# A change to a kernel

A Trainium2 kernel in raw Bass. Each change is traced through the code before it is run; then its result is given, and at the end why.

## The kernel

This version passes the check below. Parts that the changes do not touch are left out, as marked.

~~~python
from contextlib import ExitStack
import concourse.bass as bass
from concourse import mybir
F32 = mybir.dt.float32
F32R = mybir.dt.float32r
BF16 = mybir.dt.bfloat16
U16 = mybir.dt.uint16
U32 = mybir.dt.uint32
ALU = mybir.AluOpType
ACT = mybir.ActivationFunctionType
AX = mybir.AxisListType
P = 128
B, S, C = 32, 64, 256
TOK = B * S
NT = TOK // P
KC = C // P
HID = 704
NH, G, D = 16, 8, 128
HPG = NH // G
E, CAP, FF = 8, 64, 1024
# ... lines 21 to 27 left out
for _name, _n in (("w", KC), ("u", KC), ("ln_w", KC), ("ln_b", KC), ("sq", KC), ("sk", KC), ("sv", KC),
                  ("sqx", KC), ("qln_w", 1), ("qln_b", 1), ("kln_w", 1), ("kln_b", 1), ("qxln_w", 1),
                  ("qxln_b", 1), ("kxln_w", 1), ("kxln_b", 1), ("smooth", 2 * NH), ("b1", FF // P),
                  ("wq_s", 1), ("wk_s", 1), ("wv_s", 1), ("wqx_s", 1), ("proj_in", 1), ("proj_w", 1)):
    PARAM_COLS[_name] = (sum(n for _, n in PARAM_COLS.values()), _n)
N_PARAM = sum(n for _, n in PARAM_COLS.values())
# ... lines 34 to 39 stand in the diff
        ins.then_inc(self.sem, 1)
        self.n += 1
    def settle(self):
        self.eng.wait_ge(self.sem, self.base + self.n)
    def __call__(self, ins):
        self.mark(ins)
        self.settle()
def build_program(nc, x, ctxT, params, w1T, w3T, w2T, wqT, wkT, wvT, wqxT, wkvxT, wprojT, routerT,
                  fw1T, fw2T, fb2, out):
    ctx = ExitStack()
    with ctx:
        def sb(name, shape, dt=F32, stack=ctx):
            return stack.enter_context(nc.sbuf_tensor(name, shape, dt))
        def sem(name):
            return ctx.enter_context(nc.semaphore(name))
        x_res = sb("x_res", [P, NT, C])
        par = sb("par", [P, N_PARAM])
        ident = sb("ident", [P, P])
        ones = sb("ones", [P, P])
        stat6 = sb("stat6", [P, NT, 6])
        mean = sb("mean", [P, NT])
        var = sb("var", [P, NT])
        rstd = sb("rstd", [P, NT])
        st_a = sb("st_a", [P, NT])
        st_b = sb("st_b", [P, NT])
        st_c = sb("st_c", [P, NT])
        rs0 = sb("rs0", [P, NT])
        def col(name, i=0, n=1):
# ... lines 68 to 81 stand in the diff
    dve_chain(nc.vector.scalar_tensor_tensor(t, y0, -0.5, y0, ALU.mult, ALU.mult))
    dve_chain(nc.vector.tensor_tensor(t, t, v, ALU.mult))
    dve_chain(nc.vector.scalar_tensor_tensor(y, t, 1.5, y0, ALU.add, ALU.mult))
# ... lines 85 to 92 left out
    chain(nc.vector.tensor_scalar(k["mean"][:], c[:], 0.5, None, ALU.mult))
    nc.vector.scalar_tensor_tensor(k["var"][:], a[:], 0.25, b[:], ALU.mult, ALU.add).then_inc(var_ready, 1)
# ... lines 95 to 97 left out
    nc.scalar.activation(dst, tmp, ACT.Exp, scale=-0.5).then_inc(rs_ready, 1)
def wkv_stage(k, x, ctxT, params):
    nc, sem, x_res, col, ident = k["nc"], k["sem"], k["x_res"], k["col"], k["ident"]
# ... lines 101 to 103 left out
    with ExitStack() as own:
        def sb(name, shape, dt=F32):
            return own.enter_context(nc.sbuf_tensor(name, shape, dt))
        def psum(name, shape, dt=F32):
            return own.enter_context(nc.psum_tensor(name, shape, dt))
# ... lines 109 to 119 left out
        x_in = [sem(f"x_in{i}") for i in range(4)]
# ... lines 121 to 127 stand in the diff
        pq_ready, Apq_ready = sem("wkv_pq_ready"), sem("wkv_Apq_ready")
        den_ready, rcp_ready = sem("wkv_den_ready"), sem("wkv_rcp_ready")
        y_ready, yt_ready, x_added = sem("wkv_y_ready"), sem("wkv_yt_ready"), sem("wkv_x_added")
        with nc.Block() as block:
            @block.sync
            def _(sp):
                sp.dma_start(k["par"][:], params).then_inc(par_in, 16)
                xr = x.rearrange("(j p) c -> p j c", p=P)
                for i in range(4):
                    sp.dma_start(x_res[:, 4 * i:4 * i + 4, :], xr[:, 4 * i:4 * i + 4, :]).then_inc(x_in[i], 16)
# ... lines 138 to 141 left out
            def _(pool):
# ... lines 143 to 152 left out
                for c, (h, q) in enumerate(CHUNKS):
# ... lines 154 to 170 left out
                    nc.gpsimd.tensor_tensor(buf["Aq"][i][:], buf["A"][i][:], buf["q"][i][:, :, 0:S], ALU.mult
# ... lines 172 to 178 stand in the diff
                    chain.mark(nc.vector.bn_stats(k["stat6"][:, j, :], x_res[:, j, :]))
# ... lines 180 to 184 left out
                for j in range(NT):
                    nc.vector.tensor_scalar(z[:, j, :], x_res[:, j, :], k["mean"][:, j:j + 1],
                                            k["rstd"][:, j:j + 1], ALU.subtract, ALU.mult).then_inc(z_ready, 1)
# ... lines 188 to 244 left out
                for m in range(NT // 2):
                    dve.wait_ge(yt_ready, m + 1)
                    nc.vector.tensor_tensor(x_res[:, 2 * m:2 * m + 2, :], x_res[:, 2 * m:2 * m + 2, :],
                                            y_ps[m % 2][:].rearrange("p (j c) -> p j c", j=2), ALU.add
# ... lines 249 to 255 stand in the diff
                for n in range(2 * (NT // 4)):
                    h, g = divmod(n, NT // 4)
                    act.wait_ge(zT_ready, n + 1)
                    nc.scalar.activation(k65[:, h, 8 * g:8 * g + 8, 1:], zT_ps[n % 4][:].rearrange("p (b s) -> p b s", s=S),
                                         ACT.Copy).then_inc(k_ready, 1)
# ... lines 261 to 305 left out
def pipeline(eng, step, rounds, width, lag, peel_last=False, peel=1):
# ... lines 307 to 317 left out
class Unit:
    def __init__(self, i, o, width, rounds, back=0):
        static = isinstance(i, int)
        self.n = width * i + o - back
        self.o = (o - back) % width
        self.live = not static or 0 <= self.n < width * rounds
        self.static = static
    def count(self, per=1, more=0):
        return self.n * per + more
    def before(self, units, per=1):
        if self.static and self.n < units:
            return None
        return (self.n - units + 1) * per
# ... lines 331 to 337 stand in the diff
    BANK = 512
    HH = HID // 2
    WIDTH = 4
    ROUNDS = NT // WIDTH
    with ExitStack() as own:
        def sb(name, shape, dt=F32):
            return own.enter_context(nc.sbuf_tensor(name, shape, dt))
        def psum(name, shape, dt=F32):
            return own.enter_context(nc.psum_tensor(name, shape, dt))
# ... lines 347 to 349 left out
        w2q = sb("w2q", [P, HC, C], BF16)
        asum = sb("asum", [P, 4])
# ... lines 352 to 357 stand in the diff
        cur = [sb(f"tf_cur{i}", [P, 2]) for i in range(4)]
        xq = [sb(f"tf_xq{i}", [P, C], BF16) for i in range(2)]
        xqT = [sb(f"tf_xqT{i}", [P, C], BF16) for i in range(2)]
# ... lines 361 to 373 left out
        w13_in, w2_in = sem("w13_in"), sem("w2_in")
# ... lines 375 to 381 stand in the diff
        hq_ready, hT_ready, hqT_ready = sem("tf_hq_ready"), sem("tf_hT_ready"), sem("tf_hqT_ready")
        y_ready, x_added = sem("tf_y_ready"), sem("tf_x_added")
        with nc.Block() as block:
            @block.sync
            def _(sp):
                for raw, w in zip(raw13, (w1T, w3T)):
                    sp.dma_start(raw[:], w.rearrange("(h p) n -> p h n", p=P)).then_inc(w13_in, 16)
                full = (HC - 1) * P
# ... lines 390 to 402 stand in the diff
                dve_mean_var(k, chain, var_ready)
# ... lines 404 to 417 left out
                    chain.mark(nc.vector.tensor_scalar(z[:, j, :], x_res[:, j, :], k["mean"][:, j:j + 1],
                                                       k["rstd"][:, j:j + 1], ALU.subtract, ALU.mult))
# ... lines 420 to 483 left out
                        dve.wait_ge(hq_ready, mid.count(1, 1))
# ... lines 485 to 494 stand in the diff
                    if mid.live:
                        for c in range(2):
# ... lines 497 to 499 left out
                            nc.scalar.activation(gate[:, c * HH:(c + 1) * HH], h1_ps[c][:, 0:HH], ACT.Silu,
                                                 scale=cur[mid.o][:, 0:1]).then_inc(gate_ready, 1)
                    if late.live:
                        par = late.o % 2
# ... lines 504 to 568 left out
def ln_quant_stage(k, xq8):
    nc, sem, x_res, ident, col = k["nc"], k["sem"], k["x_res"], k["ident"], k["col"]
# ... lines 571 to 573 left out
    with ExitStack() as own:
        def sb(name, shape, dt=F32):
            return own.enter_context(nc.sbuf_tensor(name, shape, dt))
# ... lines 577 to 580 left out
        m = sb("lq_m", [P, 4 * KC, W], BF16)
# ... lines 582 to 594 stand in the diff
                    for j in range(NT):
                        chain.mark(nc.vector.bn_stats(k["stat6"][:, j, :], src[:, j, :]))
# ... lines 597 to 601 left out
                    for j in range(NT):
                        ins = nc.vector.tensor_scalar(z[:, j, :], src[:, j, :], k["mean"][:, j:j + 1],
# ... lines 604 to 610 left out
                for g in range(NG):
# ... lines 612 to 614 left out
                    nc.vector.memset(k["st"][1][:, 0:1], 0.0).then_inc(xq_ready, 1)
            @block.tensor
            def _(pe):
                for n in range(NG * KC):
# ... lines 619 to 622 left out
                    for j in range(GT):
                        last = nc.tensor.transpose(zT_ps[n % 4][:, j * P:(j + 1) * P],
                                                   z[:, GT * g + j, h * P:(h + 1) * P], ident[:])
# ... lines 626 to 632 stand in the diff
                              LN_BEFORE["quant"] + r + 1, chain, rs_ready)
                act.wait_ge(inv_ready, 1)
                for g in range(NG):
                    for h in range(KC):
                        n = g * KC + h
                        act.wait_ge(zT_ready, n + 1)
                        nc.scalar.activation(lnT[g % 2][:, h, :], zT_ps[n % 4][:], ACT.Identity, scale=col("ln_w", h),
                                             bias=col("ln_b", h)).then_inc(lnT_ready, 1)
# ... lines 641 to 643 left out
                    for q in range(4):
                        for h in range(KC):
# ... lines 646 to 652 stand in the diff
    GU = 2
    HU = GU * HPG
    UT = G // GU
    WIDTH = 2 * UT
    ROUNDS = NT // 2
# ... lines 658 to 664 stand in the diff
        def sb(nm, shape, dt=F32):
            return own.enter_context(nc.sbuf_tensor(f"{name}_{nm}", shape, dt))
        def psum(nm, shape, dt=F32):
# ... lines 668 to 683 stand in the diff
        pscale = sb("pscale", [P, 1])
        sq = sb("sq", [P, QW + KW])
# ... lines 686 to 696 left out
        bank_of = [j % 3 for j in range(2 * WIDTH - 1)] + [1]
        qT_ps = psum("qT_ps", [P, QW])
        kT_ps = psum("kT_ps", [P, KW])
# ... lines 700 to 709 stand in the diff
        qn_ready, kn_ready = sg("qn_ready"), sg("kn_ready")
        qT_ready, kT_ready = sg("qT_ready"), sg("kT_ready")
        sc_done, max_ready, exp_ready = sg("sc_done"), sg("max_ready"), sg("exp_ready")
        rsum_ready, pn_ready = sg("rsum_ready"), sg("pn_ready")
        pt_done, pT_ready, pv_done = sg("pt_done"), sg("pT_ready"), sg("pv_done")
# ... lines 715 to 748 stand in the diff
            return 2 * i + (o - back) // UT
# ... lines 750 to 758 left out
        with nc.Block() as block:
# ... lines 760 to 793 stand in the diff
                        nc.gpsimd.tensor_tensor(cat[out8.o % 2][:], tb[:], mb[:], ALU.subtract).then_inc(cat_ready, 1)
                    if soft.live:
# ... lines 796 to 798 left out
                        nc.gpsimd.tensor_tensor(
                            pn[:].rearrange("p (a t) -> p a t", a=4), pe_s[:].rearrange("p (a t) -> p a t", a=4),
                            rsum[:].unsqueeze(2).broadcast_to([P, 4, S]), ALU.mult).then_inc(pn_ready, 1)
                pipeline(pool, step, ROUNDS, WIDTH, 3, peel_last=True)
            @block.vector
            def _(dve):
                prep = Chain(dve, prep_done)
# ... lines 806 to 832 stand in the diff
                    def norm_guess():
# ... lines 834 to 910 left out
                    if pj.live and pj.o % UT == UT - 1:
                        dve.wait_ge(pj_done, pj.count(1, 1))
                        xt = x_res[:, bass.ds(tile_of(i, o, 4), 1), :].rearrange("p a c -> p (a c)")
                        nc.vector.scalar_tensor_tensor(xt, pj_ps[:, 0:C], pscale[:], xt, ALU.mult, ALU.add
                                                       ).then_inc(x_added, 1)
                pipeline(dve, step, ROUNDS, WIDTH, 4)
# ... lines 917 to 922 stand in the diff
                def step(i, o):
                    u, sm, pv = units(i, o, 0, 1, 2)
                    if u.live:
                        act.wait_ge(q_done, u.count(1, 1))
                        wait_unit(act, var_ready, u.before(1))
                        nc.scalar.activation(sq[:, 0:QW], q_bank(u)[:], ACT.Square).then_inc(sqq_ready, 1)
                        act.wait_ge(kv_done, u.count(1, 1))
                        nc.scalar.activation(sq[:, QW:QW + KW], kv_bank(u)[:, 0:KW], ACT.Square).then_inc(sqk_ready, 1)
                        wait_unit(act, pv_done, u.before(4))
                        nc.scalar.activation(v_s[u.o % 4][:], kv_bank(u)[:, KW:2 * KW], ACT.Copy).then_inc(v_ready, 1)
# ... lines 933 to 944 left out
                    if pv.live:
                        act.wait_ge(pt_done, pv.count(1, 1))
                        for b in range(2):
                            rows = slice(b * S, (b + 1) * S)
                            nc.scalar.activation(pT[rows, :, :, b, :], po_ps[rows, 0:GU * P].rearrange(
                                "p (g h s) -> p g h s", g=GU, h=HPG), ACT.Copy).then_inc(pT_ready, 1)
                    if sm.live:
# ... lines 952 to 954 left out
                        for a in range(4):
                            nc.scalar.activation(pe_s[:, a * S:(a + 1) * S], sc_ps[:, a * S:(a + 1) * S], ACT.Exp,
                                                 bias=nmax[:, a:a + 1], accum_out=psum_s[:, a:a + 1]
                                                 ).then_inc(exp_ready, 1)
# ... lines 959 to 967 stand in the diff
                        for part in range(2):
                            last = nc.tensor.matmul(out_ap, x_col(h), w_pair[part][:, h, c0:c1], start=(n == 0),
# ... lines 970 to 972 left out
                def step(i, o):
                    u, t, pv, pj = units(i, o, 0, 1, 2, 4)
                    if u.live:
                        gp, tp = u.o % UT, (u.o // UT) % 2
                        if gp == 0:
                            pe.wait_ge(xqf_ready, tile_of(i, o) + 1)
# ... lines 979 to 982 left out
                        kv = kv_bank(u)
                        if own_kv:
                            split_product(kv[:, 0:KW], lambda h: xqf[tp][:, KC + h, :], wk, gp * KW, (gp + 1) * KW)
                            last = split_product(kv[:, KW:2 * KW], lambda h: xqf[tp][:, 2 * KC + h, :], wv,
# ... lines 987 to 998 stand in the diff
                        pe.wait_ge(kn_ready, t.count(1, 1))
# ... lines 1000 to 1004 left out
                        for a in range(GU):
                            last = nc.tensor.transpose(kT_ps[:, a * P:(a + 1) * P], kn[:, a * P:(a + 1) * P], ident[:])
                        last.then_inc(t_done, 1)
                    if pv.live:
                        pe.wait_ge(pn_ready, pv.count(1, 1))
                        wait_unit(pe, y_ready, pv.before(1))
                        for g in range(GU):
                            last = nc.tensor.transpose(po_ps[:, g * P:(g + 1) * P], pn[:, g * P:(g + 1) * P], ident[:])
# ... lines 1013 to 1018 stand in the diff
                        for a in range(HU):
                            for part in range(2):
                                last = nc.tensor.matmul(pj_ps[:, 0:C], cat[pj.o % 2][:, a * P:(a + 1) * P],
# ... lines 1022 to 1024 left out
                        last.then_inc(pj_done, 1)
                    if t.live:
# ... lines 1027 to 1029 left out
                        for g in range(GU):
                            for b in range(2):
                                a = g * 2 + b
                                last = nc.tensor.matmul(sc_ps[:, a * S:(a + 1) * S], qT[:, a * P:(a + 1) * P],
# ... lines 1034 to 1043 left out
def routed_ffn_stage(k, routerT, fw1T, fw2T, fb2, out):
    nc, sem, x_res, ident, col = k["nc"], k["sem"], k["x_res"], k["ident"], k["col"]
# ... lines 1046 to 1050 left out
    with ExitStack() as own:
        def sb(name, shape, dt=F32):
            return own.enter_context(nc.sbuf_tensor(name, shape, dt))
        def psum(name, shape, dt=F32):
            return own.enter_context(nc.psum_tensor(name, shape, dt))
# ... lines 1056 to 1075 left out
        y_ps = [psum(f"rf_y_ps{i}", [P, 512]) for i in range(2)]
        lg_ps = psum("rf_lg_ps", [P, 512])
# ... lines 1078 to 1084 stand in the diff
        h_ready, hT_ready, y_ready, x_added = sem("rf_h_ready"), sem("rf_hT_ready"), sem("rf_y_ready"), sem("rf_x_added")
        counts_read, out_done = sem("rf_counts_read"), sem("out_done")
        with nc.Block() as block:
            @block.sync
            def _(sp):
                sp.dma_start(rw[:], routerT.rearrange("(h p) n -> p h n", p=P)).then_inc(rw_in, 16)
                sp.dma_start(w1[:], fw1T.rearrange("(h p) n -> p h n", p=P)).then_inc(w_in, 16)
                sp.dma_start(w2[:], fw2T.rearrange("(h p) n -> p h n", p=P)).then_inc(w_in, 16)
                sp.dma_start(b2[:], fb2.broadcast_to([P, C])).then_inc(b2_in, 16)
                outr = out.rearrange("(j p) c -> p j c", p=P)
                for j in range(0, NT, 2):
                    sp.wait_ge(x_added, j + 2)
                    sp.dma_start(outr[:, j:j + 2, :], x_res[:, j:j + 2, :]).then_inc(out_done, 16)
                sp.wait_ge(out_done, 16 * (NT // 2))
            @block.gpsimd
            def _(pool):
# ... lines 1101 to 1105 left out
                nc.gpsimd.affine_select(out=tri[:], in_=tri[:], compare_op=ALU.is_ge, fill=0.0, base=0,
                                        pattern=[[1, P]], channel_multiplier=-1).then_inc(consts, 1)
# ... lines 1108 to 1114 stand in the diff
                dve_mean_var(k, chain, var_ready)
# ... lines 1116 to 1118 left out
                for j in range(NT):
                    nc.vector.tensor_scalar(z[:, j, :], x_res[:, j, :], k["mean"][:, j:j + 1],
                                            k["rstd"][:, j:j + 1], ALU.subtract, ALU.mult).then_inc(z_ready, 1)
# ... lines 1122 to 1160 left out
                for j in range(NT):
# ... lines 1162 to 1164 left out
                    chain(nc.vector.tensor_tensor(t_s[:], y_ps[j % 2][:, 0:C], b2[:], ALU.add))
                    nc.vector.scalar_tensor_tensor(x_res[:, j, :], t_s[:], gate[:, j:j + 1], x_res[:, j, :],
# ... lines 1167 to 1173 stand in the diff
                for n in range(NG * KC):
                    g, h = divmod(n, KC)
                    act.wait_ge(zTp_ready, n + 1)
                    nc.scalar.activation(zT[:, h, g * W:(g + 1) * W], zT_ps[n % 2][:], ACT.Copy).then_inc(zT_ready, 1)
# ... lines 1178 to 1234 left out
def kernel(**inputs):
# ... lines 1236 to 1268 left out
    for name, a in arrays.items():
        a = np.ascontiguousarray(a)
        feed[f"in_{name}"] = a
        args.append(nc.dram_tensor(f"in_{name}", a.shape, mybir.dt.from_np(a.dtype), kind="ExternalInput").ap())
    args.append(nc.dram_tensor("out_x", (TOK, C), F32, kind="ExternalOutput").ap())
# ... lines 1274 to 1276 left out
~~~

## The check

Each version is built for the chip and then run in the instruction-level simulator with its race detector on. The run must end, and the outputs must be finite and agree with the reference within bounds. A version can fail by a data race, a semaphore race, a deadlock, NaN or inf, wrong values, a read of memory that it has not written, or a refusal by the build. The simulator fills memory that was never written with NaN and refuses most reads of bytes that still belong to an earlier tile. The race detector takes semaphore waits and drains, with what follows from them, as order. Queue order serves between TensorE's matmuls and transposes, except in the row-tile case below; on another engine it does not order a compute instruction's write after an earlier compute instruction's read, whatever the distance. It also counts as data races, when nothing orders them, two engines on one PSUM bank and 32-partition quadrant, reads included; two matmuls from different row tiles of one tiling mode into one bank and quadrant; and two Pool instructions in which different Q7 cores both read or both write the same 16 partitions, the cores being counted from each operand's start partition. A wait on an engine's compute instruction covers its earlier compute instructions. Most reads of SBUF or PSUM bytes last written under another tensor's name are refused, padding included.

## Change 1, to the kernel above

~~~diff
--- before.py
+++ after.py
@@ -34,6 +34,9 @@
 class Chain:
     def __init__(self, eng, sem):
         self.eng, self.sem, self.base, self.n = eng, sem, 0, 0
+    def on(self, eng):
+        self.eng = eng
+        return self
     def at(self, base):
         self.base, self.n = base, 0
     def mark(self, ins):
@@ -68,14 +71,16 @@
             at, _ = PARAM_COLS[name]
             return par[:, at + i:at + i + n]
         tok = dict(nc=nc, ctx=ctx, sb=sb, sem=sem, x_res=x_res, par=par, col=col, ident=ident, ones=ones,
-                   ln_var_ready=sem("ln_var_ready"), ln_rs_ready=sem("ln_rs_ready"), stat6=stat6, mean=mean, var=var, rstd=rstd, st=(st_a, st_b, st_c), rs0=rs0)
+                   ln_var_ready=sem("ln_var_ready"), ln_rs_ready=sem("ln_rs_ready"),
+                   dve_chain=Chain(None, sem("dve_done")), act_chain=Chain(None, sem("act_done")), stat6=stat6, mean=mean, var=var, rstd=rstd, st=(st_a, st_b, st_c), rs0=rs0)
         wkv_stage(tok, x, ctxT, params)
-        ternary_ffn_stage(tok, w1T, w3T, w2T)
         with ExitStack() as held:
+            aw = attention_weights(tok, held)
+            ternary_ffn_stage(tok, w1T, w3T, w2T, aw, self_chunks(tok, aw, wqT, wkT, wvT, wprojT))
             xq8 = sb("xq8", [P, 4 * KC, TOK], BF16, held)
             ln_quant_stage(tok, xq8)
-            attention_stage(tok, "self", xq8, (wqT, wkT, wvT), wprojT, ctxT)
-            attention_stage(tok, "cross", xq8, (wqxT, wkvxT), wprojT, ctxT)
+            attention_stage(tok, "self", xq8, aw, None, ctxT)
+            attention_stage(tok, "cross", xq8, aw, cross_chunks(tok, aw, wqxT, wkvxT, wprojT), ctxT)
         routed_ffn_stage(tok, routerT, fw1T, fw2T, fb2, out)
 LN_BEFORE = {"wkv": 0, "ternary": 1, "quant": 2, "routed": 4}
 def rsqrt_newton(dve_chain, nc, y, y0, v, t):
@@ -121,7 +126,6 @@
         par_in, v_in = sem("par_in"), [sem(f"v_in{i}") for i in range(KC)]
         consts, fills = sem("consts"), sem("wkv_fills")
         var_ready, rs_ready = k["ln_var_ready"], k["ln_rs_ready"]
-        dve_done, act_done, pool_done = sem("wkv_dve_done"), sem("wkv_act_done"), sem("wkv_pool_done")
         z_ready, zT_ready, k_ready = sem("wkv_z_ready"), sem("wkv_zT_ready"), sem("wkv_k_ready")
         gaps_ready, exps_ready = sem("wkv_gaps_ready"), sem("wkv_exps_ready")
         E2v_ready, Ev_ready = sem("wkv_E2v_ready"), sem("wkv_Ev_ready")
@@ -172,7 +176,7 @@
                                             ).then_inc(Apq_ready, 1)
             @block.vector
             def _(dve):
-                chain = Chain(dve, dve_done)
+                chain = k["dve_chain"].on(dve)
                 for j in range(NT):
                     if j % 4 == 0:
                         dve.wait_ge(x_in[j // 4], 16)
@@ -249,7 +253,7 @@
                                             ).then_inc(x_added, 1)
             @block.scalar
             def _(act):
-                chain = Chain(act, act_done)
+                chain = k["act_chain"].on(act)
                 nc.scalar.preload_act_table_set(LN_EXP_SET)
                 act_rsqrt(act, nc, k["rs0"][:], k["var"][:], k["st"][2][:], var_ready, LN_BEFORE["wkv"] + 1,
                           chain, rs_ready)
@@ -331,7 +335,131 @@
 def wait_unit(eng, sem, value):
     if value is not None:
         eng.wait_ge(sem, value)
-def ternary_ffn_stage(k, w1T, w3T, w2T):
+def attention_weights(k, stack):
+    nc, sem = k["nc"], k["sem"]
+    def pair(name, shape):
+        return [stack.enter_context(nc.sbuf_tensor(f"{name}{p}", shape, F32R)) for p in range(2)]
+    return dict(
+        q=pair("wq", [P, KC, NH * D]), k=pair("wk", [P, KC, G * D]), v=pair("wv", [P, KC, G * D]),
+        p=pair("wp", [P, NH, C]),
+        sums=stack.enter_context(nc.sbuf_tensor("w_sums", [P, 3, NH], F32)),
+        scales=stack.enter_context(nc.sbuf_tensor("w_scales", [P, 4 * KC], F32)),
+        arrived=[sem(f"w_arrived{i}") for i in range(6)], scales_ready=sem("w_scales_ready"),
+        sums_ready=sem("w_sums_ready"), scaled=sem("w_scaled"), centred=sem("w_centred"), upper=sem("w_upper"),
+        lower_pool=sem("w_lower_pool"), lower_dve=sem("w_lower_dve"))
+class Chunk:
+    def __init__(self, pair, pick, src, centred=False, scales=()):
+        self.src, self.centred, self.scales = src, centred, scales
+        self.upper, self.lower = (pick(t) if len(pick(t).shape) == 2 else pick(t).rearrange("p a n -> p (a n)")
+                                  for t in pair)
+    def scale_of(self, head):
+        return self.scales[head * len(self.scales) // NH]
+def heads_of(w):
+    return w.rearrange("p (h d) -> p h d", d=D)
+def proj_chunks(aw, wprojT, row0):
+    half = NH // 2
+    return [Chunk(aw["p"], lambda t, a=a: t[:, a * half:(a + 1) * half, :],
+                  wprojT[row0 + a * half * D:row0 + (a + 1) * half * D, :].rearrange("(c p) n -> p c n", p=P))
+            for a in range(2)]
+def self_chunks(k, aw, wqT, wkT, wvT, wprojT):
+    def scale(kind, h):
+        return aw["scales"][:, kind * KC + h:kind * KC + h + 1]
+    def halves(w):
+        return w.rearrange("(h p) n -> p h n", p=P)
+    q = [Chunk(aw["q"], lambda t, h=h: t[:, h, :], wqT[h * P:(h + 1) * P, :], True, [scale(0, h)])
+         for h in range(KC)]
+    return q + [Chunk(aw["k"], lambda t: t[:], halves(wkT), True, [scale(1, h) for h in range(KC)]),
+                Chunk(aw["v"], lambda t: t[:], halves(wvT), False, [scale(2, h) for h in range(KC)])
+                ] + proj_chunks(aw, wprojT, 0)
+def cross_chunks(k, aw, wqxT, wkvxT, wprojT):
+    kv = wkvxT.rearrange("(h p) n -> p h n", p=P)
+    q = [Chunk(aw["q"], lambda t, h=h: t[:, h, :], wqxT[h * P:(h + 1) * P, :], True,
+               [aw["scales"][:, 3 * KC + h:3 * KC + h + 1]]) for h in range(KC)]
+    return q + [Chunk(aw["k"], lambda t: t[:], kv[:, :, 0:G * D], True),
+                Chunk(aw["v"], lambda t: t[:], kv[:, :, G * D:2 * G * D])] + proj_chunks(aw, wprojT, NH * D)
+def load_weights(sp, aw, work, chunks, wait_free):
+    for i, c in enumerate(chunks):
+        if i >= len(work):
+            wait_free(i - len(work))
+        w = work[i % len(work)][:]
+        dst = w if len(c.src.shape) == 2 else w.rearrange("p (a n) -> p a n", a=c.src.shape[1])
+        sp.dma_start(dst, c.src).then_inc(aw["arrived"][i], 16)
+def lower_part(eng, aw, work, chunks, i, nth_upper, done):
+    eng.wait_ge(aw["upper"], nth_upper + 1)
+    c = chunks[i]
+    eng.tensor_tensor(c.lower, work[i % len(work)][:], c.upper.bitcast(F32), ALU.subtract).then_inc(done, 1)
+N_CHUNKS, N_CENTRED, N_SCALED, CROSS_SCALED = 6, 3, 4, 2
+CROSS_UPPER = (0, 1, 2, 3, 4, 5)
+CROSS_ON_DVE, CROSS_ON_POOL = (1, 2, 3), (0, 4, 5)
+def self_weights_act(act, nc, aw, work, chunks):
+    act.wait_ge(aw["scales_ready"], 4)
+    def scale(i):
+        c, w = chunks[i], work[i % len(work)][:]
+        act.wait_ge(aw["arrived"][i], 16)
+        if c.centred:
+            for h in range(NH):
+                head = heads_of(w)[:, h, :]
+                last = nc.scalar.activation(head, head, ACT.Copy, scale=c.scale_of(h),
+                                            accum_out=aw["sums"][:, i, h:h + 1])
+        else:
+            for h in range(KC):
+                half = w[:, h * G * D:(h + 1) * G * D]
+                last = nc.scalar.activation(half, half, ACT.Copy, scale=c.scales[h])
+        last.then_inc(aw["scaled"], 1)
+    for i in range(N_SCALED):
+        scale(i)
+        if i:
+            act.wait_ge(aw["centred"], i)
+            nc.scalar.activation(chunks[i - 1].upper, work[(i - 1) % len(work)][:], ACT.Copy
+                                 ).then_inc(aw["upper"], 1)
+def self_weights_pool(pool, nc, aw, work, chunks, col):
+    for n, (scales, wscale) in enumerate((("sq", "wq_s"), ("sk", "wk_s"), ("sv", "wv_s"), ("sqx", "wqx_s"))):
+        nc.gpsimd.tensor_scalar(aw["scales"][:, n * KC:(n + 1) * KC], col(scales, 0, KC), col(wscale), None,
+                                ALU.mult).then_inc(aw["scales_ready"], 1)
+    for i, c in enumerate(chunks):
+        w = work[i % len(work)][:]
+        if c.centred:
+            pool.wait_ge(aw["scaled"], i + 1)
+            nc.gpsimd.tensor_scalar(aw["sums"][:, i, :], aw["sums"][:, i, :], -1.0 / D, None, ALU.mult
+                                    ).then_inc(aw["sums_ready"], 1)
+            pool.wait_ge(aw["sums_ready"], i + 1)
+            nc.gpsimd.tensor_tensor(heads_of(w), heads_of(w),
+                                    aw["sums"][:, i, :].unsqueeze(2).broadcast_to([P, NH, D]), ALU.add
+                                    ).then_inc(aw["centred"], 1)
+        else:
+            if c.scales:
+                pool.wait_ge(aw["scaled"], i + 1)
+            else:
+                pool.wait_ge(aw["arrived"][i], 16)
+            nc.gpsimd.tensor_copy(c.upper, w).then_inc(aw["upper"], 1)
+        lower_part(nc.gpsimd, aw, work, chunks, i, i, aw["lower_pool"])
+def cross_weights_act(act, nc, aw, work, chunks):
+    for i, c in enumerate(chunks[0:CROSS_SCALED]):
+        w = work[i % len(work)][:]
+        act.wait_ge(aw["arrived"][i], 32)
+        nc.scalar.activation(w, w, ACT.Copy, scale=c.scales[0]).then_inc(aw["scaled"], 1)
+    for i in CROSS_UPPER:
+        c = chunks[i]
+        if c.centred:
+            act.wait_ge(aw["centred"], N_CENTRED + i + 1)
+        else:
+            act.wait_ge(aw["arrived"][i], 32)
+        nc.scalar.activation(c.upper, work[i % len(work)][:], ACT.Copy).then_inc(aw["upper"], 1)
+def cross_weights_dve(dve, nc, aw, work, chunks):
+    for i, c in enumerate(chunks):
+        w = heads_of(work[i % len(work)][:])
+        if c.centred:
+            if c.scales:
+                dve.wait_ge(aw["scaled"], N_SCALED + i + 1)
+            else:
+                dve.wait_ge(aw["arrived"][i], 32)
+            nc.vector.tensor_reduce(aw["sums"][:, i, :], w, AX.X, ALU.add).then_inc(aw["sums_ready"], 1)
+            dve.wait_ge(aw["sums_ready"], N_CENTRED + i + 1)
+            nc.vector.scalar_tensor_tensor(w, aw["sums"][:, i, :].unsqueeze(2).broadcast_to([P, NH, D]), -1.0 / D,
+                                           w, ALU.mult, ALU.add).then_inc(aw["centred"], 1)
+        if i in CROSS_ON_DVE:
+            lower_part(nc.vector, aw, work, chunks, i, N_CHUNKS + CROSS_UPPER.index(i), aw["lower_dve"])
+def ternary_ffn_stage(k, w1T, w3T, w2T, aw, self_w):
     nc, sem, x_res, ident = k["nc"], k["sem"], k["x_res"], k["ident"]
     HC = -(-HID // P)
     TAIL = HID - (HC - 1) * P
@@ -352,6 +480,7 @@
         ws = sb("ws", [P, 4])
         iws = sb("iws", [P, 4])
         z = sb("tf_z", [P, NT, C])
+        work = [sb(f"tf_work{i}", [P, KC * G * D]) for i in range(3)]
         amax = sb("tf_amax", [P, NT])
         qs = sb("tf_qs", [P, NT])
         tsc = sb("tf_tsc", [P, NT, 2])
@@ -375,7 +504,6 @@
         cleared, idb_ready = sem("tf_cleared"), sem("idb_ready")
         asum_ready, wsum_ready, w_ready = sem("asum_ready"), sem("wsum_ready"), sem("tf_w_ready")
         var_ready, rs_ready = k["ln_var_ready"], k["ln_rs_ready"]
-        dve_done, act_done = sem("tf_dve_done"), sem("tf_act_done")
         unit_done = sem("tf_unit_done")
         xq_ready, xT_ready, xqT_ready = sem("tf_xq_ready"), sem("tf_xT_ready"), sem("tf_xqT_ready")
         h_ready, gate_ready, hm_ready = sem("tf_h_ready"), sem("tf_gate_ready"), sem("tf_hm_ready")
@@ -390,13 +518,15 @@
                 sp.dma_start(raw2[:, 0:HC - 1, :], w2T[0:full, :].rearrange("(a p) n -> p a n", p=P)
                              ).then_inc(w2_in, 16)
                 sp.dma_start(raw2[0:TAIL, HC - 1, :], w2T[full:HID, :]).then_inc(w2_in, 16)
+                load_weights(sp, aw, work, self_w, lambda i: sp.wait_ge(aw["lower_pool"], i + 1))
             @block.gpsimd
             def _(pool):
                 nc.gpsimd.memset(asum[:], 0.0).then_inc(cleared, 1)
                 nc.gpsimd.tensor_copy(identb[:], ident[:]).then_inc(idb_ready, 1)
+                self_weights_pool(pool, nc, aw, work, self_w, k["col"])
             @block.vector
             def _(dve):
-                chain = Chain(dve, dve_done)
+                chain = k["dve_chain"].on(dve)
                 for j in range(NT):
                     chain.mark(nc.vector.bn_stats(k["stat6"][:, j, :], x_res[:, j, :]))
                 chain.settle()
@@ -485,10 +615,11 @@
                 pipeline(dve, step, ROUNDS, WIDTH, 4, peel=2)
             @block.scalar
             def _(act):
-                chain = Chain(act, act_done)
+                chain = k["act_chain"].on(act)
                 nc.scalar.preload_act_table_set(LN_EXP_SET)
                 act_rsqrt(act, nc, k["rs0"][:], k["var"][:], k["st"][2][:], var_ready, LN_BEFORE["ternary"] + 1,
                           chain, rs_ready)
+                self_weights_act(act, nc, aw, work, self_w)
                 nc.scalar.preload_act_table(ACT.Silu)
                 def step(i, o):
                     u, mid, late = (Unit(i, o, WIDTH, ROUNDS, b) for b in (0, 1, 3))
@@ -582,13 +713,13 @@
         inv = sb("lq_inv", [P, 4 * KC])
         zT_ps = [own.enter_context(nc.psum_tensor(f"lq_zT_ps{i}", [P, 512], F32)) for i in range(4)]
         var_ready, rs_ready = k["ln_var_ready"], k["ln_rs_ready"]
-        dve_done, act_done, inv_ready = sem("lq_dve_done"), sem("lq_act_done"), sem("lq_inv_ready")
+        inv_ready = sem("lq_inv_ready")
         z_ready, zT_ready, y_ready, xq_ready = sem("lq_z_ready"), sem("lq_zT_ready"), sem("lq_y_ready"), sem("lq_xq_ready")
         lnT_ready = sem("lq_lnT_ready")
         with nc.Block() as block:
             @block.vector
             def _(dve):
-                chain = Chain(dve, dve_done)
+                chain = k["dve_chain"].on(dve)
                 nc.vector.reciprocal(inv[:], col("sq", 0, 4 * KC)).then_inc(inv_ready, 1)
                 for r in range(2):
                     src = x_res if r == 0 else z
@@ -626,7 +757,7 @@
                     last.then_inc(zT_ready, 1)
             @block.scalar
             def _(act):
-                chain = Chain(act, act_done)
+                chain = k["act_chain"].on(act)
                 nc.scalar.preload_act_table_set(LN_EXP_SET)
                 for r in range(2):
                     act_rsqrt(act, nc, k["rs0"][:], k["var"][:], k["st"][2][:], var_ready,
@@ -646,7 +777,7 @@
                             a = q * KC + h
                             nc.scalar.activation(y[g % 2][:, a, :], lnT[g % 2][:, h, :], ACT.Copy,
                                                  scale=inv[:, a:a + 1]).then_inc(y_ready, 1)
-def attention_stage(k, kind, xq8, weights, wprojT, ctxT):
+def attention_stage(k, kind, xq8, aw, chunks, ctxT):
     nc, sem, x_res, ident, col = k["nc"], k["sem"], k["x_res"], k["ident"], k["col"]
     own_kv = kind == "self"
     name = kind[0]
@@ -658,7 +789,6 @@
     QW, KW = HU * D, GU * D
     NQ = 3 if own_kv else 1
     Q0 = 0 if own_kv else 3
-    CHUNK = 2048
     scale = float(D) ** -0.5
     pre = "" if own_kv else "x"
     with ExitStack() as own:
@@ -668,16 +798,11 @@
             return own.enter_context(nc.psum_tensor(f"{name}_{nm}", shape, dt))
         def sg(nm):
             return sem(f"{name}_{nm}")
-        wq = [sb(f"wq{p}", [P, KC, NH * D], F32R) for p in range(2)]
-        wp = [sb(f"wp{p}", [P, NH, C], F32R) for p in range(2)]
-        if own_kv:
-            wk = [sb(f"wk{p}", [P, KC, G * D], F32R) for p in range(2)]
-            wv = [sb(f"wv{p}", [P, KC, G * D], F32R) for p in range(2)]
-        else:
-            wkx, wvx = sb("wkx", [P, KC, G * D]), sb("wvx", [P, KC, G * D])
+        wq, wk, wv, wp = (aw[n] for n in "qkvp")
+        if not own_kv:
             ctx_t = [sb(f"ctx{i}", [P, KC, P]) for i in range(2)]
-        raw = [sb(f"raw{i}", [P, CHUNK]) for i in range(2)]
-        hsum = sb("hsum", [P, NH])
+            work = [sb(f"work{i}", [P, KC * G * D]) for i in range(3)]
+            ctx_p = [[sb(f"ctxp{i}{p}", [P, KC, P], F32R) for p in range(2)] for i in range(2)]
         xqf = [sb(f"xqf{i}", [P, NQ * KC, P], F32R) for i in range(2)]
         lnp = sb("lnp", [P, 2])
         ism = sb("ism", [P, NH])
@@ -700,10 +825,11 @@
         sc_ps = psum("sc_ps", [P, 4 * S])
         po_ps = psum("po_ps", [P, 512])
         pj_ps = psum("pj_ps", [P, 512])
-        raw_in = [sg(f"raw_in{i}") for i in range(2)]
-        lo_ready, prep_done, w_direct = sg("lo_ready"), sg("prep_done"), sg("w_direct")
+        prep_done = sg("prep_done")
+        if not own_kv:
+            ctx_in, ctx_upper, ctx_ready = [sg(f"ctx_in{i}") for i in range(2)], sg("ctx_upper"), sg("ctx_ready")
         pT_cleared = sg("pT_cleared")
-        xqf_ready, ctx_in = sg("xqf_ready"), [sg(f"ctx_in{i}") for i in range(2)]
+        xqf_ready = sg("xqf_ready")
         q_done, kv_done, t_done = sg("q_done"), sg("kv_done"), sg("t_done")
         sqq_ready, sqk_ready, v_ready = sg("sqq_ready"), sg("sqk_ready"), sg("v_ready")
         var_ready, rs_ready = sg("var_ready"), sg("rs_ready")
@@ -715,34 +841,6 @@
         r_ready, cadd_ready = sg("r_ready"), sg("cadd_ready")
         y_ready, cat_ready, pj_done, x_added = sg("y_ready"), sg("cat_ready"), sg("pj_done"), sg("x_added")
         norm_steps, cat_steps, act_steps = sg("norm_steps"), sg("cat_steps"), sg("act_steps")
-        steps = []
-        if own_kv:
-            wqT, wkT, wvT = weights
-            for h in range(KC):
-                steps.append((wqT[h * P:(h + 1) * P, :], col("sq", h), col("wq_s"), True, wq[0][:, h, :], wq[1][:, h, :], None))
-            for h in range(KC):
-                steps.append((wkT[h * P:(h + 1) * P, :], col("sk", h), col("wk_s"), True, wk[0][:, h, :], wk[1][:, h, :], None))
-                steps.append((wvT[h * P:(h + 1) * P, :], col("sv", h), col("wv_s"), False, wv[0][:, h, :], wv[1][:, h, :], None))
-        else:
-            wqxT, wkvxT = weights
-            for h in range(KC):
-                steps.append((wqxT[h * P:(h + 1) * P, :], col("sqx", h), col("wqx_s"), True, wq[0][:, h, :], wq[1][:, h, :], None))
-            for h in range(KC):
-                steps.append((wkvxT[h * P:(h + 1) * P, 0:G * D], None, None, True, None, None, wkx[:, h, :]))
-        half = NH // 2
-        row0 = 0 if own_kv else NH * D
-        for a in range(2):
-            src = wprojT[row0 + a * half * D:row0 + (a + 1) * half * D, :].rearrange("(c p) n -> p c n", p=P)
-            steps.append((src, None, None, False, wp[0][:, a * half:(a + 1) * half, :],
-                          wp[1][:, a * half:(a + 1) * half, :], None))
-        n_hi = [sum(1 for s in steps[:i + 1] if s[4] is not None) for i in range(len(steps))]
-        n_plain = [sum(1 for s in steps[:i + 1] if s[6] is not None) for i in range(len(steps))]
-        def raw_view(i, shape):
-            n = 1
-            for s in shape[1:]:
-                n *= s
-            v = raw[i % 2][:, 0:n]
-            return v if len(shape) == 2 else v.rearrange("p (c n) -> p c n", c=shape[1])
         def units(i, o, *backs):
             return [Unit(i, o, WIDTH, ROUNDS, b) for b in backs]
         def tile_of(i, o, back=0):
@@ -760,34 +858,41 @@
             @block.sync
             def _(sp):
                 if not own_kv:
-                    for h in range(KC):
-                        sp.dma_start(wvx[:, h, :], wkvxT[h * P:(h + 1) * P, G * D:2 * G * D]).then_inc(w_direct, 16)
-                for i, s in enumerate(steps):
-                    if i >= 2:
-                        sp.wait_ge(lo_ready, i - 1)
-                    sp.dma_start(raw_view(i, s[0].shape), s[0]).then_inc(raw_in[i % 2], 16)
-                if not own_kv:
                     cv = ctxT.rearrange("(h p) t -> p h t", p=P)
                     for t in range(2):
                         sp.dma_start(ctx_t[t][:], cv[:, :, t * P:(t + 1) * P]).then_inc(ctx_in[t], 16)
+                    load_weights(sp, aw, work, chunks, lambda i: sp.wait_ge(aw["lower_dve"], CROSS_ON_DVE.index(i) + 1)
+                                 if i in CROSS_ON_DVE else
+                                 sp.wait_ge(aw["lower_pool"], N_CHUNKS + CROSS_ON_POOL.index(i) + 1))
                     with sp.Fori(1, ROUNDS) as i:
                         for t in range(2):
-                            sp.wait_ge(kv_done, WIDTH * i + UT * (t + 1) - WIDTH)
+                            sp.wait_ge(ctx_ready, 2 * i - 1 + t)
                             sp.dma_start(ctx_t[t][:], cv[:, :, bass.ds((2 * i + t) * P, P)]).then_inc(ctx_in[t], 16)
             @block.gpsimd
             def _(pool):
                 nc.gpsimd.memset(pT[:], 0.0).then_inc(pT_cleared, 1)
-                def convert(t, par):
+                def convert(t, par, fill):
+                    if not own_kv:
+                        pool.wait_ge(ctx_in[par], 16 * fill)
                     nc.gpsimd.tensor_copy(xqf[par][:], xq8[:, Q0 * KC:(Q0 + NQ) * KC, bass.ds(t * P, P)]
                                           ).then_inc(xqf_ready, 1)
-                convert(0, 0)
+                    if not own_kv:
+                        nc.gpsimd.tensor_copy(ctx_p[par][0][:], ctx_t[par][:]).then_inc(ctx_upper, 1)
+                        pool.wait_ge(ctx_upper, t + 1)
+                        nc.gpsimd.tensor_tensor(ctx_p[par][1][:], ctx_t[par][:], ctx_p[par][0][:].bitcast(F32),
+                                                ALU.subtract).then_inc(ctx_ready, 1)
+                convert(0, 0, 1)
+                if not own_kv:
+                    for i in CROSS_ON_POOL:
+                        lower_part(nc.gpsimd, aw, work, chunks, i, N_CHUNKS + CROSS_UPPER.index(i), aw["lower_pool"])
                 def step(i, o):
                     u, soft, out8 = units(i, o, 0, 1, 3)
                     if u.live and o % UT == 0:
                         nxt = tile_of(i, o) + 1
                         if not isinstance(nxt, int) or nxt < NT:
                             wait_unit(pool, kv_done, u.before(1))
-                            convert(nxt, (o // UT + 1) % 2)
+                            par = (o // UT + 1) % 2
+                            convert(nxt, par, i + 1 if par else i + 2)
                     if out8.live:
                         pool.wait_ge(cadd_ready, out8.count(1, 1))
                         wait_unit(pool, pj_done, out8.before(2))
@@ -806,27 +911,8 @@
                 prep.mark(nc.vector.tensor_scalar(lnp[:], col(f"q{pre}ln_w", 0, 2), scale, None, ALU.mult))
                 prep.mark(nc.vector.reciprocal(ism[:], col("smooth", 0 if own_kv else NH, NH)))
                 prep.mark(nc.vector.tensor_tensor(pscale[:], col("proj_in"), col("proj_w"), ALU.mult))
-                for i, (src, sc, wsc, centred, hi, lo, plain) in enumerate(steps):
-                    dve.wait_ge(raw_in[i % 2], 16 * (i // 2 + 1))
-                    if i:
-                        dve.wait_ge(lo_ready, i)
-                    w = raw_view(i, src.shape)
-                    if sc is not None:
-                        prep(nc.vector.tensor_scalar(w, w, sc, wsc, ALU.mult, ALU.mult))
-                    if centred:
-                        n = src.shape[1] // D
-                        wh = w.rearrange("p (h d) -> p h d", d=D)
-                        prep(nc.vector.tensor_reduce(hsum[:, 0:n], wh, AX.X, ALU.add))
-                        dst = wh if plain is None else plain.rearrange("p (h d) -> p h d", d=D)
-                        ins = nc.vector.scalar_tensor_tensor(dst, hsum[:, 0:n].unsqueeze(2).broadcast_to([P, n, D]),
-                                                             -1.0 / D, wh, ALU.mult, ALU.add)
-                        if plain is None:
-                            prep(ins)
-                        else:
-                            ins.then_inc(lo_ready, 1)
-                    if hi is not None:
-                        prep(nc.vector.tensor_copy(hi, w))
-                        nc.vector.tensor_tensor(lo, w, hi.bitcast(F32), ALU.subtract).then_inc(lo_ready, 1)
+                if not own_kv:
+                    cross_weights_dve(dve, nc, aw, work, chunks)
                 norm, catc = Chain(dve, norm_steps), Chain(dve, cat_steps)
                 def step(i, o):
                     u, sm, pv, f8, pj = units(i, o, 0, 1, 2, 3, 4)
@@ -917,6 +1003,8 @@
             @block.scalar
             def _(act):
                 nc.scalar.preload_act_table_set(LN_EXP_SET)
+                if not own_kv:
+                    cross_weights_act(act, nc, aw, work, chunks)
                 act.wait_ge(prep_done, 3)
                 act.wait_ge(pT_cleared, 1)
                 chain = Chain(act, act_steps)
@@ -959,9 +1047,9 @@
                 pipeline(act, step, ROUNDS, WIDTH, 2)
             @block.tensor
             def _(pe):
-                pe.wait_ge(lo_ready, len(steps))
                 if not own_kv:
-                    pe.wait_ge(w_direct, 16 * KC)
+                    pe.wait_ge(aw["lower_dve"], len(CROSS_ON_DVE))
+                    pe.wait_ge(aw["lower_pool"], N_CHUNKS + 1)
                 def split_product(out_ap, x_col, w_pair, c0, c1):
                     n = 0
                     for h in range(KC):
@@ -987,12 +1075,16 @@
                                                  gp * KW, (gp + 1) * KW)
                         else:
                             if gp == 0:
-                                pe.wait_ge(ctx_in[tp], 16 * (i + 1))
-                            for c, w in ((0, wkx), (KW, wvx)):
+                                pe.wait_ge(ctx_ready, tile_of(i, o) + 1)
+                            cols = slice(gp * KW, (gp + 1) * KW)
+                            for c, w in ((0, wk), (KW, wv)):
+                                n = 0
                                 for h in range(KC):
-                                    last = nc.tensor.matmul(kv[:, c:c + KW], ctx_t[tp][:, h, :],
-                                                            w[:, h, gp * KW:(gp + 1) * KW], start=(h == 0),
-                                                            stop=(h == KC - 1))
+                                    for xp, wpart in ((0, 0), (0, 1), (1, 0)):
+                                        last = nc.tensor.matmul(kv[:, c:c + KW], ctx_p[tp][xp][:, h, :],
+                                                                w[wpart][:, h, cols], start=(n == 0),
+                                                                stop=(n == 3 * KC - 1))
+                                        n += 1
                         last.then_inc(kv_done, 1)
                     if t.live:
                         pe.wait_ge(qn_ready, t.count(1, 1))
@@ -1013,6 +1105,8 @@
                         last.then_inc(pt_done, 1)
                     if pj.live:
                         gpj = pj.o % UT
+                        if not own_kv and pj.static and pj.n == 0:
+                            pe.wait_ge(aw["lower_pool"], N_CHUNKS + len(CROSS_ON_POOL))
                         pe.wait_ge(cat_ready, pj.count(1, 1))
                         if gpj == 0 and not (pj.static and pj.n < UT):
                             pe.wait_ge(x_added, tile_of(i, o, 4))
@@ -1078,7 +1172,6 @@
         w_in, b2_in, rw_in = sem("rf_w_in"), sem("rf_b2_in"), sem("rf_rw_in")
         consts = sem("rf_consts")
         var_ready, rs_ready = k["ln_var_ready"], k["ln_rs_ready"]
-        dve_done, act_done = sem("rf_dve_done"), sem("rf_act_done")
         z_ready, zTp_ready, zT_ready = sem("rf_z_ready"), sem("rf_zTp_ready"), sem("rf_zT_ready")
         lg_ready, sub_ready, exp_ready = sem("rf_lg_ready"), sem("rf_sub_ready"), sem("rf_exp_ready")
         oh_ready, cnt_ready = sem("rf_oh_ready"), sem("rf_cnt_ready")
@@ -1108,7 +1201,7 @@
                 nc.gpsimd.memset(first[:, :, 0], 0.0).then_inc(consts, 1)
             @block.vector
             def _(dve):
-                chain = Chain(dve, dve_done)
+                chain = k["dve_chain"].on(dve)
                 for j in range(NT):
                     chain.mark(nc.vector.bn_stats(k["stat6"][:, j, :], x_res[:, j, :]))
                 chain.settle()
@@ -1167,7 +1260,7 @@
                                                    ALU.mult, ALU.add).then_inc(x_added, 1)
             @block.scalar
             def _(act):
-                chain = Chain(act, act_done)
+                chain = k["act_chain"].on(act)
                 nc.scalar.preload_act_table_set(LN_EXP_SET)
                 act_rsqrt(act, nc, k["rs0"][:], k["var"][:], k["st"][2][:], var_ready, LN_BEFORE["routed"] + 1,
                           chain, rs_ready)
~~~

### Trace

1. The hunks, in order.
- `Chain.on` rebinds the engine and keeps `base` and `n`. `dve_chain` and `act_chain` are made once and used in the four LN stages.
- In `build_program`, `attention_weights(tok, held)` now runs before `ternary_ffn_stage` and stays open through quant, self and cross.
- New helpers: `Chunk`, `self_chunks`, `cross_chunks`, `load_weights`, `lower_part`, and the weight routines for ACT, Pool and DVE. Semaphores: `arrived`, `scales_ready`, `sums_ready`, `scaled`, `centred`, `upper`, `lower_pool`, `lower_dve`.
- Ternary gains three `work` tiles of 8192 bytes per partition, SP loads, a Pool routine and an ACT routine.
- Quant changes only its chains.
- Attention drops `raw`, `hsum`, `wkx`, `wvx`, `lo_ready`, `w_direct` and `steps`. Cross gains `work`, `ctx_p`, `ctx_upper`, `ctx_ready`; its kv matmuls become three-term F32R products.
- Routed changes only its chains.

2. Shared chains: do the counts drift? `settle` waits on `self.base + self.n`, and `on` does not clear `n`, so a second stage goes on from the total already reached by the same engine. `at` would reset this; the printed LN stages do not call it on these chains. Some uses are left out.

3. Self weights, first trips. ACT waits `scales_ready` 4, scales chunks 0 and 1, then waits `centred` 1. Pool waits `scaled` 1, multiplies `sums[:, 0, :]`, waits `sums_ready` 1, adds, raises `centred` to 1, and waits `upper` 1. ACT writes upper 0 and Pool writes lower 0, so `lower_pool` is 1. SP's chunk 3 waits `lower_pool` 1 and refills `work[0]`. ACT's upper read precedes that, through `upper`. No cycle appears.

4. Self weights, last trips. ACT raises `upper` three times, for chunks 0 to 2. Pool reaches chunk 3 only after waiting `upper` 3, copies its upper (4), then chunk 4 (5) and chunk 5 (6). The two incrementing engines are therefore ordered. Totals: `upper` 6, `lower_pool` 6, `centred` 3, `sums_ready` 3, `scaled` 4. They equal `N_CHUNKS`, `N_CENTRED` and `N_SCALED`.

5. Values. A q chunk is [128, 2048], 16 heads of 128. For k, `head * 2 // 16` gives half 0 for heads 0 to 7 and half 1 afterwards, matching the `(a n)` layout. v is scaled per 1024 columns and not centred. ACT's `accum_out` holds the head sum and Pool multiplies it by -1/128. The arithmetic matches the removed steps.

6. Cross weights. ACT waits `arrived[i]` 32 after the self pass left 16. DVE waits `scaled` 5 and 6, with `centred` going to 4, 5, 6. Pool's lower 0 waits `upper` 7 and lifts `lower_pool` to 7, which frees chunk 3's slot. Chunks 4 and 5 wait `lower_dve` 1 and 2. DVE lowers chunks 1, 2, 3 at `upper` 8, 9, 10; Pool lowers 4 and 5 at 11 and 12. PE waits `lower_dve` 3 and `lower_pool` 7 before q and kv, and 9 before the first projection. Does Pool's early `convert(0, 0, 1)` block this? It needs only `ctx_in[0]` 16, which SP issues first.

7. Context tiles. SP at i=1, t=0 waits `ctx_ready` 1, and at i=7, t=1 it waits 14: tiles 0 and 13, which used those buffers. `convert` fills are i+1 for odd tiles and i+2 for even ones: tile 2 waits 32 on `ctx_in[0]`. `ctx_p[par]` is rewritten after `kv_done` reaches `u.n`; for tile 2 that is 4, when tile 0's four units are done. PE waits `ctx_ready` tile+1. The product has 3*KC = 6 matmuls and stops at n=5.

8. Removed `prep` settles: do DVE's later reads of `pscale` still have an order? DVE marks three instructions and no longer settles. The Trainium skill's VectorE page says program order does not make a same-engine read-after-write safe. ACT waits `prep_done` 3 before its first Square, and the projection read follows `pj_done`, which depends on that ACT work. So `pscale` is ordered; the first reads of `lnp` and `ism` are left out.

9. Space: what sits beside the 96 KiB of weights in each stage? Ternary's printed large items are x_res 16, z 16, work 24 and weights 96 KiB, 152 in all; the rest is smaller and left out. Cross has weights 96, x_res 16, xq8 32, work 24 and small tiles, near 204 KiB.

10. Quant, in bytes per partition. Weights: 4 × 8192 for k and v, 4 × 16384 for q and p, so 98304; `w_sums` and `w_scales` add 224: 98528. Permanent: x_res 16384, par 70 columns 280, ident and ones 1024, stat6 384, seven [P, 16] tiles 448: 18520. `xq8` is 8 × 2048 × 2 = 32768. `z` holds 16 × 256 fp32: 16384. `inv` is 32. ACT reads the whole [P, 512] `zT_ps` into `lnT[g % 2][:, h, :]`, so a row is 512 wide; with W = 512, `m` is 8192. Subtotal 174424.

11. `lnT` and `y` are left out, but their indices show two buffers each: `lnT` [2, 512] and `y` [8, 512]. In fp32 they take 8192 and 32768, so the sum is 215384. The Trainium skill's SBUF page gives about 208 KiB usable. That is about 2,500 bytes over. The dtypes are not visible; `y` is the unrounded quotient that quantisation rounds, which speaks for fp32, and a bf16 `y` would fit easily. Before the change these 98528 bytes were not live in this stage.

12. Weighing. The semaphore counts, slots and products close on the printed lines. The remaining danger is the weight storage held open across `ln_quant_stage`, which runs with `xq8`, `z`, `lnT`, `y` and `m` all live. With fp32 `y` and `lnT` it exceeds SBUF on every build, before anything runs. The forecast is a refusal for space, uncertain because those two declarations are left out.

Verdict before the run: the build refuses it (chance of passing: 42 in 100).

### Result

The version passed the check.

## Why change 1 passed

A near version deadlocked:

~~~text
DeadlockException: Deadlock detected!
simulate(): machine quiescent with 18 timeline(s) still parked — deadlock:
  core 0 I-4299: parked on SemWait { wait: SyncWait { sync_type: semaphore, id: 138, ant_name: Some("w_lower_pool"), wait_mode: sem_ge_imm, wait_value: Some(7), wait_reg: None }, receive_overhead_ns: 0 }
  core 0 I-4335: parked on SemWait { wait: SyncWait { sync_type: semaphore, id: 198, ant_name: Some("c_ctx_in0"), wait_mode: sem_ge_imm, wait_value: Some(16), wait_reg: None }, receive_overhead_ns: 35 }
[cut]
~~~

From that version to this one:

~~~diff
--- before.py
+++ after.py
@@ -859,10 +859,10 @@
             def _(sp):
                 if not own_kv:
+                    cv = ctxT.rearrange("(h p) t -> p h t", p=P)
+                    for t in range(2):
+                        sp.dma_start(ctx_t[t][:], cv[:, :, t * P:(t + 1) * P]).then_inc(ctx_in[t], 16)
                     load_weights(sp, aw, work, chunks, lambda i: sp.wait_ge(aw["lower_dve"], CROSS_ON_DVE.index(i) + 1)
                                  if i in CROSS_ON_DVE else
                                  sp.wait_ge(aw["lower_pool"], N_CHUNKS + CROSS_ON_POOL.index(i) + 1))
-                    cv = ctxT.rearrange("(h p) t -> p h t", p=P)
-                    for t in range(2):
-                        sp.dma_start(ctx_t[t][:], cv[:, :, t * P:(t + 1) * P]).then_inc(ctx_in[t], 16)
                     with sp.Fori(1, ROUNDS) as i:
                         for t in range(2):
~~~

The easiest place to break is the start of the cross stage, where SP and Pool feed each other. SP's `load_weights` refills `work[0]` with chunk 3 only after `lower_pool` reaches `N_CHUNKS + CROSS_ON_POOL.index(0) + 1`, which is 6 + 0 + 1 = 7. Pool supplies that seventh count in `lower_part`, but first runs `convert(0, 0, 1)`, which opens with `pool.wait_ge(ctx_in[par], 16 * fill)`, that is 16. In the passing version SP issues `sp.dma_start(ctx_t[t][:], ...)` for both tiles before `load_weights`, so Pool's wait is met and chunk 0's lower part can follow.

The near version issued those two loads after `load_weights`. Its message shows both ends: a wait on `w_lower_pool` for 7 (likely SP) and a wait on `c_ctx_in0` for 16 (likely Pool). SP could not reach the load that Pool needed, and Pool could not reach the instruction that SP needed. The rule is in the code: each queue runs its waits in program order, so a load placed behind a wait cannot satisfy something that this wait depends on. The later refills are safe: `ctx_ready` 2i−1+t is 1 at the first and 14 at the last.

On a chip. No chip run of this version is shown, and a pass in the simulator leaves that open.

The trace in hindsight. Step 6 asked the right question and closed it with the right fact, "which SP issues first". The forecast then left it for steps 11 and 12. Step 11's sum recounts correctly (174424 + 40960 = 215384, against about 208 KiB), but its `y` and `lnT` are fp32 only by assumption; it said itself that a bf16 `y` "would fit easily". A printed neighbour, `m = sb("lq_m", [P, 4 * KC, W], BF16)`, shows that this stage does use the narrow type, so the excess of about 2,500 bytes was a guess. Step 12 then treated it as the leading fault. The version built and ran, so it does not have that fault; which assumed size, or the limit taken, was wrong is not printed. The steps on weights, slots and context counts (3, 4, 6, 7) recount correctly.

To carry over. When one queue both prefetches data and refills slots behind waits, follow each wait to its increment and check that the incrementing engine needs nothing issued later on that queue. Do not rank an excess of space above closed steps when it rests on a dtype that is not printed.
